# A change to a kernel

A Trainium2 kernel in Tile. Each change is traced through the code before it is run; then its result is given, and at the end why.

## The inputs

The reference program's inputs, by name, type and shape:

~~~text
L0_attn_x: float32 [2, 1024, 128]
L0_attn_ln_scale: float32 [128]
L0_attn_ln_bias: float32 [128]
L0_attn_wq: float32 [128, 128]
L0_attn_wk: float32 [128, 128]
L0_attn_wv: float32 [128, 128]
L0_ffn_gate_W: float32 [128, 8]
L0_ffn_W1: float32 [8, 128, 64]
L0_ffn_b1: float32 [8, 64]
L0_ffn_W2: float32 [8, 64, 128]
L0_ffn_b2: float32 [8, 128]
L0_ffn_Ws1: float32 [128, 64]
L0_ffn_bs1: float32 [64]
L0_ffn_Ws2: float32 [64, 128]
L0_ffn_bs2: float32 [128]
L0_ffn_route_scale: float32 []
L1_attn_Wq: float32 [128, 1024]
L1_attn_Wk: float32 [128, 512]
L1_attn_Wv: float32 [128, 512]
L1_attn_Wo: float32 [1024, 128]
L1_ffn_scale: float32 [128]
L1_ffn_gate_w: float32 [16, 128]
L1_ffn_gate_b: float32 [16]
L1_ffn_mlp1_w: float32 [16, 256, 128]
L1_ffn_mlp1_b: float32 [16, 256]
L1_ffn_mlp2_w: float32 [16, 128, 128]
L1_ffn_mlp2_b: float32 [16, 128]
~~~

## The kernel

This version passes the check below. Parts that the changes do not touch are left out, as marked.

~~~python
import math
from collections import Counter, defaultdict
from itertools import islice
from contextlib import ExitStack, contextmanager
import concourse.bass as bass
import concourse.tile as tile
from concourse import mybir
from concourse.masks import make_identity
F32 = mybir.dt.float32
F32R = mybir.dt.float32r
I32 = mybir.dt.int32
AF = mybir.ActivationFunctionType
ALU = mybir.AluOpType
AX = mybir.AxisListType
PE = mybir.EngineType.PE
PSUM = bass.MemoryType.PSUM
DRAM = bass.MemoryType.DRAM
D = 128
B = 2
T = 1024
NCHUNK = 4
CH = 512
TPC = 4
ORDER = """
# ... lines 25 to 28 left out
APART = (3, 7, 14, 15, 22, 23, 26, 27, 30, 31)
INV_SQRT_D = 1.0 / float(D) ** 0.5
def cols(t, w=128):
    return slice(t * w, (t + 1) * w)
def run(*gens):
    for g in gens:
        for _ in g:
            pass
class Side:
    def __init__(self, net=None):
        self.q = []
        self.net = net
    def add(self, gen):
        self.q.append(gen)
    def step(self, n=1):
        while n > 0 and self.q:
            with ExitStack() as ctx:
                if self.net is not None:
                    for ins in self.net.marks.values():
                        ctx.enter_context(self.net.tc.issue_after(ins.ins))
                if next(self.q[0], self) is self:
                    self.q.pop(0)
                else:
                    n -= 1
    def drain(self):
        while self.q:
            self.step()
class Net:
    def __init__(self, tc, aps):
        self.tc = tc
        self.nc = tc.nc
        self.a = aps
    def pool(self, ctx, name, bufs=1, space=None, side=None):
        kw = {} if space is None else {"space": space}
        if space is not DRAM:
            kw["reuse_waits"] = "tile"
        if side is not None:
            kw["side"] = side
        return ctx.enter_context(self.tc.tile_pool(name=name, bufs=bufs, **kw))
    def setup(self, ctx):
# ... lines 69 to 76 left out
        self.tok = self.pool(ctx, "tok", 2)
        self.hl = self.pool(ctx, "hl", 1)
        self.dram = self.pool(ctx, "dram", 2, DRAM)
        self.pst = self.pool(ctx, "pst", 3, PSUM)
        self.psy = self.pool(ctx, "psy", 1, PSUM)
        self.x = [self.const.tile([128, TPC, D], F32, name=f"x_{c}") for c in range(NCHUNK)]
        xin = self.a["x"].rearrange("(c t p) d -> c p t d", p=128, t=TPC)
# ... lines 84 to 86 left out
        self.ident = self.const.tile([128, 128], F32, name="ident")
        make_identity(nc, self.ident)
        ones = self.tok.tile([128, CH], F32, tag="xT", name="ones")
        nc.vector.memset(ones, 1.0)
        self.zero = self.const.tile([128, 1], F32, name="zero")
        nc.vector.memset(self.zero, 0.0)
        self.ones_r = self.const.tile([128, 128], F32R, name="ones_r")
        nc.vector.tensor_copy(self.ones_r, ones[:, 0:128])
        self.ones = ones
    def pt(self, shape, name):
        return self.pst.tile(shape, F32, tag="t", name=name)
    def rsqrt(self, v, n, name):
        nc = self.nc
        y = self.small.tile([128, n], F32, tag="rsy", name=f"rs_{name}")
        w = self.small.tile([128, n], F32, tag="rsw", name=f"rw_{name}", bufs=1)
        nc.vector.tensor_single_scalar(w.bitcast(I32), v.bitcast(I32), 1, ALU.logical_shift_right)
        nc.vector.tensor_scalar(y.bitcast(I32), w.bitcast(I32), -1.0, float(0x5F3759DF), ALU.mult, ALU.add)
        for _ in range(3):
            nc.vector.tensor_mul(w, y, y)
            nc.vector.scalar_tensor_tensor(w, w, -0.5, v, ALU.mult, ALU.mult)
            nc.vector.scalar_tensor_tensor(y, w, 1.5, y, ALU.add, ALU.mult)
        return y
    def stats(self, srcs, name):
        nc = self.nc
        n = len(srcs)
        st = self.small.tile([128, n, nc.vector.BN_STATS_DIM], F32, tag="bnst", name=f"bs_{name}", bufs=1)
        mv = self.small.tile([128, n, 2], F32, tag="bnmv", name=f"mv_{name}", bufs=2)
        for i, src in enumerate(srcs):
            nc.vector.bn_stats(st[:, i, :], src)
            nc.vector.bn_aggr(mv[:, i, :], st[:, i, :])
            if i % 2 == 1:
                yield
        return mv
    def layer_norm(self, dsts, srcs, name, mul=1.0, eps=1e-5):
        nc = self.nc
        n = len(srcs)
        mv = yield from self.stats(srcs, name)
        v = self.small.tile([128, n], F32, tag="rsv", name=f"rv_{name}")
# ... lines 125 to 133 left out
    def split(self, dst, src, lo=None):
        nc = self.nc
        k = nc.scalar.copy(dst[0], src)
        self.low_part = (lo or nc.vector).tensor_sub(dst[1], src, dst[0].bitcast(F32))
        return k
    def mm3(self, out, lhs, rhs, start=True, stop=True):
        for i, (l, r) in enumerate(((0, 0), (0, 1), (1, 0))):
            self.nc.tensor.matmul(out, lhsT=lhs[l], rhs=rhs[r], start=start and i == 0, stop=stop and i == 2)
    def transposes(self, dst, src):
        for t in range(TPC):
            self.nc.tensor.transpose(dst[:, cols(t)], src[:, t, :], self.ident)
    def attn0(self, ctx, cb, side_plan):
        nc, a = self.nc, self.a
        NG = 4
        wp = self.pool(ctx, "a0w")
        self.hot_r = wp.tile([128, CH], F32R, name="hot_r")
# ... lines 150 to 154 left out
        def weight(name):
            return [wp.tile([128, 128], F32, name=name)] + [
                wp.tile([128, 128], F32R, name=f"{name}{i}") for i in range(2)
            ]
        wq, wk_, wq0, wk0 = (weight(x) for x in ("wq", "wk", "wq0s", "wk0s"))
        wv = wp.tile([128, 128], F32, name="wv")
        lnT = wp.tile([128, 2], F32, name="lnT")
        hm = wp.tile([128, 5], F32, name="hmask")
        mexp = [wp.tile([128, TPC, 128], F32R, name=f"mexp{i}") for i in range(2)]
        id_r = [wp.tile([128, 128], F32R, name=f"id_r{i}") for i in range(2)]
        lnsb = wp.tile([128, 2, D], F32, name="lnsb")
# ... lines 166 to 178 left out
        KS = [big[b].tile([128, NG, T], F32R, name=f"KS_{b}") for b in range(B)]
        V = [[big[b].tile([128, 4, 16, 32], F32, name=f"V_{b}_{i}") for i in range(2)] for b in range(B)]
        scratch = {}
        for k, c in [(0, 0), (1, 0), (1, 1), (0, 1), (1, 2), (1, 3), (0, 2), (0, 3)]:
            scratch[c, k] = self.dram.tile([NG, 4, 32, CH], F32, tag="a0d", name=f"{'qk'[k]}d_{c}", bufs=8)
        def ones_rows(cks):
            for c, k in cks:
                nc.sync.dma_start(out=scratch[c, k][:, :, 24:32, :], in_=self.hot_r.bitcast(F32))
            yield
# ... lines 188 to 192 left out
        def constants():
            with behind("lo"):
                for b in range(B):
                    for i in range(2):
                        nc.gpsimd.memset(V[b][i][:, :, :, 8:9], 1.0)
                nc.gpsimd.tensor_copy(id_r[0], self.ident)
                nc.gpsimd.tensor_scalar_mul(id_r[1], self.ident, hm[:, 4:5])
            for x in mexp:
                nc.scalar.copy(x.rearrange("p t r -> p (t r)"), zero.to_broadcast([128, CH]))
            yield
        xns, xTs = {}, {}
        after = {}
        def behind(name):
            return self.tc.issue_after(after[name].ins)
        def ln_stats(cs):
            n = TPC * len(cs)
            st = self.small.tile([128, n, nc.vector.BN_STATS_DIM], F32, tag="bnst", name=f"bs_a0_{cs[0]}", bufs=1)
            mv = self.small.tile([128, n, 2], F32, tag="bnmv", name=f"mv_a0_{cs[0]}", bufs=2)
            for i, c in enumerate(cs):
                for t in range(TPC):
                    k = i * TPC + t
                    nc.vector.bn_stats(st[:, k, :], self.x[c][:, t, :])
                    nc.vector.bn_aggr(mv[:, k, :], st[:, k, :])
                yield mv
        def ln_scale(cs, mv):
            n = TPC * len(cs)
            v = self.small.tile([128, n], F32, tag="rsv", name=f"rv_a0_{cs[0]}")
            nc.vector.tensor_scalar(v, mv[:, :, 1], 1.000001, 1e-11, ALU.mult, ALU.add)
            rs = self.rsqrt(v, n, f"a0_{cs[0]}")
            nm = self.small.tile([128, n], F32, tag="rsn", name=f"rn_a0_{cs[0]}", bufs=2)
            after["nm"] = nc.vector.scalar_tensor_tensor(nm, mv[:, :, 0], -1.0, rs, ALU.mult, ALU.mult)
            for i, c in enumerate(cs):
                lnp[c] = (mv, rs, nm, i * TPC)
        lnp = {}
        def prep_xn(c, act=range(TPC)):
            mv, rs, nm, k = lnp[c]
            xn = xns[c] = self.tok.tile([128, TPC, D], F32, tag="xn", name=f"xn0_{c}")
            for t in range(TPC):
                src = self.x[c][:, t, :]
                j = slice(k + t, k + t + 1)
                if t in act:
                    self.marks["L"] = nc.scalar.activation(
                        xn[:, t, :], src, AF.Identity, bias=nm[:, j], scale=rs[:, j]
                    )
                else:
                    after["xn"] = nc.vector.tensor_scalar(xn[:, t, :], src, mv[:, k + t, 0:1], rs[:, j], ALU.subtract, ALU.mult)
            yield
        def prep_x0(c):
            tp = self.pt([128, CH], f"tp0_{c}")
            self.transposes(tp, xns[c])
            xT = self.tok.tile([128, CH], F32, tag="xT", name=f"xT0_{c}")
            xh = [self.hl.tile([128, CH], F32R, tag=f"fh{k}", name=f"xT{k}_{c}", bufs=3) for k in range(2)]
            self.marks["L"] = nc.scalar.activation(xh[0], tp, AF.Identity, bias=lnT[:, 1:2], scale=lnT[:, 0:1])
            nc.vector.tensor_scalar(xT, tp, lnT[:, 0:1], lnT[:, 1:2], ALU.mult, ALU.add)
            after["x"] = nc.vector.tensor_sub(xh[1], xT, xh[0].bitcast(F32))
            xTs[c] = (xT, xh)
            yield
        def prep_x(c, lo=None):
            tp = self.pt([128, CH], f"tp0_{c}")
            self.transposes(tp, xns[c])
            xT = self.tok.tile([128, CH], F32, tag="xT", name=f"xT0_{c}")
            self.marks["L"] = nc.scalar.activation(xT, tp, AF.Identity, bias=lnT[:, 1:2], scale=lnT[:, 0:1])
            yield
            xh = [self.hl.tile([128, CH], F32R, tag=f"fh{k}", name=f"xT{k}_{c}", bufs=3) for k in range(2)]
            self.marks["L"] = self.split(xh, xT, lo)
            after["lo"] = self.low_part
            xTs[c] = (xT, xh)
            yield
        def prep_q(c):
            p = self.pt([128, CH], f"pq_{c}")
            self.mm3(p, wq[1:], xTs[c][1])
            hl = [wk.tile([128, CH], F32R, tag=f"hl{k}", name=f"q{k}_{c}", bufs=4 - k) for k in range(2)]
            self.marks["L"] = self.split(hl, p)
            store(hl, (0, 0, 1), c, 0)
            if c == 0:
                loads.append((self.u0, lambda: qload(c)))
            yield
        def qload(c):
            if c > 0:
                QM[c] = wk.tile([128, NG, CH], F32R, tag="QM", name=f"QM_{c}")
            bands(QM[c], scratch[c, 0], 0 if c else 1)
        def banded(dst, w, c, k):
            p = self.pt([128, CH], f"pb{k}_{c}")
            for l, r in ((0, 0), (1, 0)):
                nc.tensor.matmul(p, lhsT=w[1 + l], rhs=xTs[c][1][r], start=l == 0, stop=False)
            return lambda: banded_low(p, dst, w, c, k)
        def banded_low(p, dst, w, c, k):
            nc.tensor.matmul(p, lhsT=w[1], rhs=xTs[c][1][1], start=False, stop=True)
            t = wk.tile([128, CH], F32R, tag="bt", name=f"bt{k}_{c}")
            self.marks["L"] = nc.scalar.activation(t, p, AF.Identity, bias=hm[:, 2 * k + 1 : 2 * k + 2], scale=hm[:, 2 * k : 2 * k + 1])
            after["b"] = nc.vector.tensor_sub(dst, p, t.bitcast(F32))
        def store(hl, order, c, k):
            d = scratch[c, k]
            for i, w in enumerate(order):
                self.marks["D"] = nc.sync.dma_start(out=d[:, :, 8 * i : 8 * i + 8, :], in_=hl[w].bitcast(F32))
            return d
        def bands(dst, d, g0):
            nc.sync.dma_start(out=dst[:, g0:].bitcast(F32), in_=d[g0:].rearrange("g j r t -> (j r) g t"))
        def prep_k(c):
            p = self.pt([128, CH], f"pk_{c}")
            self.mm3(p, wk_[1:], xTs[c][1])
            hl = [wk.tile([128, CH], F32R, tag=f"hl{k}", name=f"k{k}_{c}", bufs=4 - k) for k in range(2)]
            self.marks["L"] = self.split(hl, p)
            d = store(hl, (0, 1, 0), c, 1)
            (loads if c < 2 else late).append(
                (self.u0, lambda: bands(KS[c // 2][:, :, cols(c % 2, CH)], d, 1 if c < 2 else 0))
            )
            yield
        loads, late = [], []
        def prep_v(c):
            xT = xTs[c][0]
            p = self.pt([128, CH], f"pv_{c}")
            for t in range(TPC):
                nc.tensor.matmul(p[:, cols(t)], lhsT=xT[:, cols(t)], rhs=wv, start=True, stop=True)
            self.marks["L"] = nc.scalar.copy(
                V[c // 2][c % 2][:, :, :, 0:8], p.rearrange("p (t h d) -> p t h d", t=4, h=16)
            )
            yield
        def prep_res(c):
            xn = xns[c]
            with ExitStack() as ctx:
                ctx.enter_context(behind("lo"))
                nc.gpsimd.tensor_mul(xn, xn, lnsb[:, 0:1, :].to_broadcast([128, TPC, D]))
                nc.gpsimd.tensor_add(xn, xn, lnsb[:, 1:2, :].to_broadcast([128, TPC, D]))
                nc.gpsimd.tensor_add(self.x[c], self.x[c], xn)
            yield
        def prep_b(c, w, k, dst):
            banded(dst, w, c, k)()
            yield
        def weights0():
            with self.tc.issue_after(self.marks["D"].ins):
                self.ffn0_weights()
            yield
        QM = {}
        mxs = {}
        sts = []
        QX = {}
        def s_unit(n, t, h, pr):
            c, g = groups[n]
            if n not in mxs:
                mxs[n] = self.small.tile([128, 2, 4, TPC], F32, tag="mx", name=f"mx_{n}", bufs=3)
            ps = ps_s.tile([128, 2, CH], F32, tag="s", name=f"s_{n}_{t}_{h}_{pr}")
            for k in range(2):
                r = slice(32 * (2 * pr + k), 32 * (2 * pr + k) + 24)
                with ExitStack() as ctx:
                    if len(sts) > 5:
                        ctx.enter_context(self.tc.issue_after(sts[-5].ins))
                    self.last_s = nc.tensor.matmul(
                        ps[:, k, :], lhsT=QM[c][r, g, cols(t)], rhs=KS[c // 2][r, g, cols(h, CH)], start=True, stop=True
                    )
                if k == 0:
                    yield
            with behind("nm"):
                self.marks["V"] = nc.vector.tensor_reduce(
                    mxs[n][:, h, 2 * pr : 2 * pr + 2, t : t + 1], ps, AX.X, ALU.max, negate=True
                )
        def dense(ps, k):
            for _ in range(k):
                nc.tensor.matmul(ps, lhsT=self.ones_r, rhs=self.hot_r, start=True, stop=True)
        def s_finish(n):
            m = mxs.pop(n)
            x = mexp[n % 2]
            nc.vector.tensor_tensor(
                x.rearrange("p t (j r) -> p j t r", j=4)[:, :, :, 24], m[:, 0], m[:, 1], ALU.min
            )
            def row():
                c, g = groups[n]
                ps = self.pt([128, CH], f"qx_{n}")
                nc.tensor.matmul(ps, lhsT=id_r[1], rhs=QM[c][:, g, :], start=True, stop=False)
                for t in range(TPC):
                    nc.tensor.matmul(ps[:, cols(t)], lhsT=x[:, t, :], rhs=id_r[0], start=False, stop=t == 3)
                QX[n] = wk.tile([128, CH], F32R, tag="QX", name=f"QX_{n}", bufs=3)
                nc.scalar.copy(QX[n], ps)
            due[now[0] + 4].append(row)
        pairs = [None, None]
        sts.clear()
        def st_unit(n, kt, j, wide=False):
            c, g = groups[n]
            if j % 2 == 0:
                pairs[0] = ptp.tile([128, 2, CH], F32, tag="pt", name=f"pt_{n}_{kt}_{j}")
                pairs[1] = ps_s.tile([128, 2, CH], F32, tag="s", name=f"stw_{n}_{kt}_{j}") if wide else None
            e = pairs[0][:, j % 2, :]
            w = pairs[1]
            ps = self.pt([128, CH], f"st_{n}_{kt}_{j}") if w is None else w[:, j % 2, :]
            sts.append(
                nc.tensor.matmul(
                    ps, lhsT=KS[c // 2][32 * j : 32 * j + 25, g, cols(kt)], rhs=QX[n][32 * j : 32 * j + 25, :],
                    start=True, stop=True,
                )
            )
            if w is None:
                self.marks["A"] = nc.scalar.activation(e, ps, AF.Exp, scale=INV_SQRT_D)
            elif j % 2 == 1:
                self.marks["A"] = nc.scalar.activation(pairs[0], w, AF.Exp, scale=INV_SQRT_D)
            return e
        avs = {}
        def av_half(n, kt, i, es):
            c, g = groups[n]
            if (kt, i) == (0, 0):
                avs[n] = self.psy.tile([128, CH], F32, tag="y", name=f"av_{n}")
            q = cols(i, 256)
            def av(j):
                return nc.tensor.matmul(
                    avs[n][cols(j, 32), q], lhsT=V[c // 2][kt // 4][:, kt % 4, 4 * g + j, :], rhs=es[j][:, q],
                    start=kt == 0 and i == 0, stop=kt == 7 and i == 1, tile_position=(0, 32 * j),
                )
            if (kt, i) == (0, 0) and n % 4 == 0:
                dense(avs[n], BURST)
            first = av(3)
            with self.tc.issue_after(first.ins):
                for j in (2, 1, 0):
                    av(j)
        def av_finish(n):
            o = wk.tile([128, CH], F32, tag="avs", name=f"avs_{n}", bufs=1)
            nc.scalar.copy(o, avs.pop(n))
            due[now[0] + 5].append(lambda: av_add(n, o))
        def av_add(n, o):
            c, g = groups[n]
            tp = self.pt([128, CH], f"avt_{n}")
            for t in range(TPC):
                nc.tensor.transpose(tp[:, cols(t)], o[:, cols(t)], self.ident)
            tv = tp.rearrange("p (m e) -> p m e", e=32)
            rz = self.small.tile([128, 16], F32, tag="rz", name=f"rz_{n}")
            nc.vector.reciprocal(rz, tv[:, :, 8])
            ov = self.small.tile([128, 16, 8], F32, tag="ov", name=f"ov_{n}", bufs=1)
            nc.vector.tensor_mul(ov, tv[:, :, 0:8], rz.unsqueeze(2).to_broadcast([128, 16, 8]))
            self.nx[("a0", c)] += 1
            xs = self.x[c][:, :, cols(g, 32)]
            nc.gpsimd.tensor_add(xs, xs, ov.rearrange("p (t h) e -> p t (h e)", t=4))
        groups = [(c, g) for c in range(NCHUNK) for g in range(NG)]
        s_stream = [(n, t, h, pr) for n in range(16) for t in range(TPC) for h in range(2) for pr in range(2)]
        s_stream[:16] = [(0, t, h, pr) for h in range(2) for t in range(TPC) for pr in range(2)]
        t_stream = [(n, kt, j) for n in range(16) for kt in range(8) for j in range(4)]
        LEAD = 19
        BURST = 5
        AVLAG = 4
        hot = self.psy.tile([128, CH], F32, tag="y", name="hot")
        manual = self.tc.manual_schedule(engines={PE})
        manual.__enter__()
        dense(hot, 20)
        for mv in ln_stats((0,)):
            ln_scale((0,), mv)
        run(prep_xn(0, (1, 3)))
        st123 = ln_stats((1, 2, 3))
        with behind("xn"):
            next(st123)
        run(prep_x0(0))
        with behind("x"):
            next(st123)
            mv = next(st123)
        with self.tc.issue_after(self.marks["L"].ins):
            for w in (wk_, wq):
                self.split(w[1:], w[0], nc.gpsimd)
        dense(hot, 4)
        QM[0] = wk.tile([128, NG, CH], F32R, tag="QM", name="QM_0")
        low = [
            banded(QM[0][:, 0, :], wq0, 0, 0),
            banded(KS[0][:, 0, cols(0, CH)], wk0, 0, 1),
        ]
        for f in low:
            f()
        dense(hot, 8)
        with behind("b"), self.tc.issue_after(self.marks["L"].ins):
            ln_scale((1, 2, 3), mv)
            run(prep_xn(1))
        x1, x2, x3 = (prep_x(c, nc.gpsimd) for c in (1, 2, 3))
        lead = {
            0: (1, prep_k(0)),
            1: (2, prep_q(0)),
            2: (2, x1),
            3: (1, x1, prep_v(0), constants(), prep_res(0), prep_res(1)),
            4: (4,),
            5: (1, prep_b(1, wk0, 1, KS[0][:, 0, cols(1, CH)])),
            6: (1, prep_k(1), prep_xn(2)),
            7: (1, prep_v(1)),
            8: (1, prep_q(1)),
            9: (4, x2),
            10: (2, x2, prep_xn(3)),
            11: (1, prep_k(2)),
            12: (1, prep_q(2)),
            13: (2, x3),
            14: (2, x3, prep_res(2), prep_res(3)),
            15: (1, prep_k(3)),
            16: (1, prep_q(3)),
            17: (1, prep_v(2)),
            18: (1, prep_v(3)),
        }
        side = Side(self)
        def warm(k):
            with self.tc.issue_after(self.last_s.ins):
                dense(hot, k)
        def s_gen():
            for n, t, h, pr in s_stream:
                yield from s_unit(n, t, h, pr)
                if (t, h, pr) == (3, 1, 1):
                    s_finish(n)
                yield
        sg = s_gen()
        now = [0]
        due = defaultdict(list)
        def tick():
            for f in due.pop(now[0], ()):
                f()
            now[0] += 1
        at = defaultdict(list)
        for n in range(16):
            for i in range(16):
                at[32 * n + 3 + AVLAG + (2 * i + 2 if i < 8 else 2 * i)].append((n, i // 2, i % 2))
        with manual_end(manual):
            for u in range(2 * LEAD):
                next(sg)
                self.u0 = u
                if u % 2 == 1:
                    k, *gens = lead[u // 2]
                    for g in gens:
                        side.add(islice(g, 1))
                        side.drain()
                    warm(k)
                while loads and loads[0][0] + 3 <= u:
                    with self.tc.issue_after(self.marks["D"].ins):
                        loads.pop(0)[1]()
                tick()
            while loads:
                loads.pop(0)[1]()
            es = {}
            over = False
            plan = {24: weights0, **side_plan}
            u = 0
            while at or due:
                if u in (8, 136, 264):
                    qload(u // 128 + 1)
                if u in (40, 60):
                    late.pop(0)[1]()
                if u in plan:
                    side.add(plan[u]())
                if over:
                    if u % 2 == 0:
                        side.step(2 if u % 4 == 0 else 1)
                elif u % (4 if u < 160 else 10 if u < 300 else 6) == 2 and side.q:
                    side.step()
                if u == 160:
                    assert not side.q
                if u < 9 and u % 2 == 0:
                    warm(2)
                if u < len(t_stream):
                    es[t_stream[u]] = st_unit(*t_stream[u], over)
                over = next(sg, True) is True
                for n, kt, i in at.pop(u, ()):
                    av_half(n, kt, i, [es[n, kt, j] for j in range(4)])
                    if (kt, i) == (7, 1):
                        due[now[0] + 1].append(lambda n=n: av_finish(n))
                        if n == 7:
                            cb.close()
                tick()
                u += 1
            side.drain()
    def topk(self, sc, k, E, name):
        nc = self.nc
        n = sc.shape[1]
        idx = self.idx[:, 0:E].unsqueeze(1).to_broadcast([128, n, E])
        s1 = self.small.tile([128, n, 1], F32, tag="tk1", name=f"tk1_{name}")
        eq = self.small.tile([128, n, E], F32, tag="tk2", name=f"tk2_{name}", bufs=2)
        work = self.small.tile([128, n, E], F32, tag="tk3", name=f"tk3_{name}", bufs=2)
        sel = self.small.tile([128, n, E], F32, tag="tk4", name=f"tk4_{name}", bufs=2)
        first = self.small.tile([128, n, 1], F32, tag="tk5", name=f"tk5_{name}")
        for i in range(k):
            cur = sc if i == 0 else work
            m = first if i == 0 else s1
            nc.vector.tensor_reduce(m, cur, AX.X, ALU.max)
            nc.vector.tensor_tensor(eq, cur, m.to_broadcast([128, n, E]), ALU.is_equal)
            nc.vector.tensor_mul(eq, eq, idx)
            nc.vector.tensor_reduce(s1, eq, AX.X, ALU.max)
            nc.vector.tensor_tensor(eq, eq, s1.to_broadcast([128, n, E]), ALU.is_equal)
            if i + 1 < k:
                nc.vector.scalar_tensor_tensor(work, eq, -3.0e38, cur, ALU.mult, ALU.add)
            if i == 0:
                nc.vector.tensor_copy(sel, eq)
            else:
                nc.vector.tensor_add(sel, sel, eq)
            yield
        return sel, first
    def normalise(self, w, E, name):
        nc = self.nc
        n = w.shape[1]
        s = self.small.tile([128, n, 1], F32, tag="nrm", name=f"nrm_{name}")
        nc.vector.tensor_reduce(s, w[:, :, 0:E], AX.X, ALU.add)
        nc.vector.reciprocal(s, s)
        nc.vector.tensor_mul(w[:, :, 0:E], w[:, :, 0:E], s.to_broadcast([128, n, E]))
    def ffn0_weights(self):
        nc, a = self.nc, self.a
        wp = self.f0wp
        ld = nc.sync.dma_start
        self.f0gw = wp.tile([128, 8], F32, name="f0gw")
        self.f0w1 = [wp.tile([128, 576], F32, name="f0w1")] + [wp.tile([128, 576], F32R, name=f"f0w1{i}") for i in range(2)]
        self.f0b1 = wp.tile([128, 5], F32, name="f0b1")
        self.f0w2 = wp.tile([128, 5, 128], F32, name="f0w2")
        self.f0rs = wp.tile([128, 1], F32, name="f0rs")
        self.idx = self.const.tile([128, 16], F32, name="idx")
        ld(out=self.f0w1[0], in_=a["f0w1"])
        ld(out=self.f0gw, in_=a["f0gw"])
        ld(out=self.f0b1, in_=a["f0b1"])
        ld(out=self.f0w2, in_=a["f0w2"])
        ld(out=self.f0rs, in_=a["f0rs"].to_broadcast([128, 1]))
        ld(out=self.idx, in_=a["idx"].to_broadcast([128, 16]))
        self.split(self.f0w1[1:], self.f0w1[0], nc.gpsimd)
        self.f0st = {}
    def ffn0_front(self, *cs):
        nc = self.nc
        E = 8
        n = TPC * len(cs)
        name = f"f0_{cs[0]}"
        assert all(self.nx[("a0", c)] == 4 for c in cs)
        xls = [self.tok.tile([128, TPC, D], F32, tag="xn", name=f"f0xl_{c}") for c in cs]
        yield from self.layer_norm(
            [xl[:, t, :] for xl in xls for t in range(TPC)], [self.x[c][:, t, :] for c in cs for t in range(TPC)], name
        )
        def pt(shape, name):
            if self.psu is not None:
                return self.psu.tile(shape, F32, tag="v", name=name, bufs=1)
            return self.pt(shape, name)
        xTs, xhs = [], []
        for c, xl in zip(cs, xls):
            tp = pt([128, CH], f"f0tp_{c}")
            self.transposes(tp, xl)
            xT = self.tok.tile([128, CH], F32, tag="xT", name=f"f0T_{c}")
            nc.scalar.copy(xT, tp)
            xTs.append(xT)
            yield
        for c, xT in zip(cs, xTs):
            xh = [self.hl.tile([128, CH], F32R, tag=f"fh{k}", name=f"f0x{k}_{c}", bufs=3) for k in range(2)]
            self.split(xh, xT)
            xhs.append(xh)
            yield
        lg = pt([128, n, E], f"f0lg_{cs[0]}")
        for i, xT in enumerate(xTs):
            for t in range(TPC):
                nc.tensor.matmul(lg[:, TPC * i + t, :], lhsT=xT[:, cols(t)], rhs=self.f0gw, start=True, stop=True)
        sc = self.small.tile([128, n, E], F32, tag="f0sc", name=f"sc_{name}", bufs=2)
        nc.scalar.activation(sc, lg, AF.Exp, scale=-1.0)
        yield
        nc.vector.tensor_scalar(sc, sc, 1.0, None, ALU.add)
        nc.vector.reciprocal(sc, sc)
        nc.vector.tensor_scalar(sc, sc, self.f0rs, None, ALU.mult)
        yield
        sel, _ = yield from self.topk(sc, 2, E, name)
        g = self.small.tile([128, n, E + 1], F32, tag="f0g", name=f"g_{name}", bufs=2)
        nc.vector.memset(g[:, :, E : E + 1], 1.0)
        nc.vector.tensor_mul(g[:, :, 0:E], sc, sel)
        self.normalise(g, E, name)
        yield
        for i, c in enumerate(cs):
            gp = pt([E + 1, CH], f"f0gp_{c}")
            self.transposes(gp, g[:, TPC * i : TPC * i + TPC, :])
            gT = self.hl.tile([128, CH], F32, tag="fgT", name=f"f0gT_{c}", bufs=3)
            nc.scalar.copy(gT[64 : 65 + E], gp)
            gd = self.dram.tile([E, CH], F32, tag="f0gd", name=f"f0gd_{c}", bufs=4)
            nc.sync.dma_start(out=gd, in_=gT[64 : 64 + E])
            self.f0st[c] = (xhs[i], gT, gd)
            yield
    def ffn0_up(self, c):
        nc, wk = self.nc, self.f0k
        xh, gT, gd = self.f0st[c]
        gb = [wk.tile([128, CH], F32, tag="f0gb", name=f"f0gb_{c}_{f}", bufs=4) for f in range(4)]
        for e in range(8):
            nc.sync.dma_start(
                out=gb[e // 2][cols(e % 2, 64), :], in_=gd[e : e + 1, :].to_broadcast([64, CH])
            )
        hs = []
        for f in (4, 0, 1, 2, 3):
            m = 128 if f < 4 else 64
            if self.psu is None:
                p = self.pt([128, CH], f"f0p_{c}_{f}")
            else:
                p = self.psu.tile([128, CH], F32, tag="u", name=f"f0p_{c}_{f}", bufs=3)
            self.mm3(p[:m], [w[:, 128 * f : 128 * f + m] for w in self.f0w1[1:]], xh)
            h = gT if f == 4 else wk.tile([128, CH], F32, tag="f0h", name=f"f0h_{c}_{f}", bufs=6)
            nc.scalar.activation(h[:m], p[:m], AF.Gelu, bias=self.f0b1[:m, f : f + 1])
            if f < 4:
                (nc.gpsimd if f in (0, 2) else nc.vector).tensor_mul(h, h, gb[f])
            hs.append((h, m if f < 4 else 73, f))
            if self.early:
                yield
        self.f0st[c] = hs
        yield
    def ffn0_down(self, c):
        nc = self.nc
        hs = self.f0st.pop(c)
        whole = self.early
        if whole:
            y = self.psy.tile([128, TPC, D], F32, tag="y", name=f"f0y_{c}")
        for t in range(TPC):
            yt = y[:, t, :] if whole else self.pt([128, D], f"f0y_{c}_{t}")
            for h, m, f in hs:
                nc.tensor.matmul(yt, lhsT=h[:m, cols(t)], rhs=self.f0w2[:m, f, :], start=f == 4, stop=f == 3)
            if not whole:
                xt = self.x[c][:, t, :]
                nc.vector.tensor_add(xt, xt, yt)
                self.nx[("f0", c)] += 1
            yield
        if whole:
            nc.vector.tensor_add(self.x[c], self.x[c], y)
            self.nx[("f0", c)] += 4
        yield
    def attn1_weights(self, ctx):
        nc, a = self.nc, self.a
        wp = self.pool(ctx, "a1w", side="right")
        ld = nc.sync.dma_start
        self.cos = wp.tile([128, T], F32, name="cos")
        self.sin = wp.tile([128, T], F32, name="sin")
        self.cmask = wp.tile([128, CH], F32, name="cmask")
        self.bmask = wp.tile([4, 4, 1], F32, name="bmask")
        self.a1wq = [wp.tile([128, 1024], F32R, name=f"a1wq{i}") for i in range(2)]
        self.a1wk = [wp.tile([128, 512], F32R, name=f"a1wk{i}") for i in range(2)]
        self.a1wvo = [wp.tile([128, 4, 256], F32R, name=f"a1wvo{i}") for i in range(2)]
        for ws, nm, i in ((self.a1wk, "a1wk", 0), (self.a1wq, "a1wq", 0), (self.a1wq, "a1wq", 1)):
            raw = self.tok.tile([128, CH], F32, tag="xT", name=f"r_{nm}{i}")
            ld(out=raw, in_=a[nm][:, cols(i, CH)])
            yield
            self.split([w[:, cols(i, CH)] for w in ws], raw, nc.gpsimd)
            yield
        for kv in range(4):
            raw = self.tok.tile([128, CH], F32, tag="xT", name=f"r_wvo{kv}")
            ld(out=raw[:, 0:128], in_=a["a1wvT"][:, kv, :])
            ld(out=raw[:, 128:384].rearrange("p (h d) -> p h d", h=2), in_=a["a1wo"][:, 2 * kv : 2 * kv + 2, :])
            yield
            p = self.pt([128, 256], f"wvo_{kv}")
            nc.tensor.matmul(p, lhsT=raw[:, 0:128], rhs=raw[:, 128:384], start=True, stop=True)
            self.split([w[:, kv, :] for w in self.a1wvo], p)
            yield
        ld(out=self.cos, in_=a["cos"])
        ld(out=self.sin, in_=a["sin"])
        ld(out=self.cmask, in_=a["cmask"])
        ld(out=self.bmask, in_=a["bmask"])
        yield
    def attn1_pools(self, ctx):
        self.a1x = self.pool(ctx, "a1x", 1, side="right")
        self.a1p = self.pool(ctx, "a1p", 2, side="right")
        self.a1r = self.pool(ctx, "a1r", 2, side="right")
        self.a1k = self.pool(ctx, "a1wkp", 2, side="right")
        rp = self.pool(ctx, "a1rows", side="right")
        self.rows = [rp.tile([128, 4, 128], F32R, name=f"rows_{i}") for i in range(3)]
        self.four_r = rp.tile([128, 128], F32R, name="four_r")
        for r in self.rows:
            self.nc.gpsimd.memset(r.bitcast(F32), 0.0)
        self.nc.gpsimd.memset(self.four_r.bitcast(F32), 0.0)
        self.nc.gpsimd.tensor_copy(self.four_r[0:4], self.ones_r[0:4].bitcast(F32))
    def attn1_x(self, b):
        return [self.a1x.tile([128, 2, CH], F32R, tag=f"a1xT{k}", name=f"a1xT{k}_{b}") for k in range(2)]
    def attn1_front(self, b, xh, i):
# ... lines 742 to 744 left out
        xl = self.tok.tile([128, TPC, D], F32, tag="xn", name=f"a1xl_{c}")
# ... lines 746 to 753 left out
    def rope(self, dst, p, i, name):
        nc, wk = self.nc, self.a1r
        cs = cols(i, CH)
        A = wk.tile([128, CH], F32, tag="rA", name=f"rA_{name}", bufs=2)
        Bt = wk.tile([128, CH], F32, tag="rB", name=f"rB_{name}")
        nc.vector.tensor_mul(A, p, self.cos[:, cs])
        nc.vector.tensor_mul(Bt[0:64], p[64:128], self.sin[64:128, cs])
        nc.vector.tensor_mul(Bt[64:128], p[0:64], self.sin[0:64, cs])
        nc.gpsimd.tensor_add(A, A, Bt)
        nc.scalar.copy(dst[0], A)
        nc.gpsimd.tensor_sub(dst[1], A, dst[0].bitcast(F32))
    def attn1_proj(self, b, kv, xh):
        nc, pp = self.nc, self.a1p
        K = [pp.tile([128, T], F32R, tag=f"K{k}", name=f"K{k}_{b}_{kv}") for k in range(2)]
        Q = [pp.tile([128, 2, T], F32R, tag=f"Q{k}", name=f"Q{k}_{b}_{kv}") for k in range(2)]
        V = pp.tile([128, 8, 2, 129], F32, tag="V", name=f"V_{b}_{kv}")
# ... lines 770 to 794 left out
    def rows_apart(self, b, kv, qc):
        return 16 * b + 4 * kv + qc in APART
    def attn1_s(self, kvt, b, kv, qc, res):
        nc, wk = self.nc, self.a1k
        K, Q, V = kvt
        m = self.small.tile([128, 4], F32, tag="a1m", name=f"m_{b}_{kv}_{qc}")
        for t in range(2):
            qt = 2 * qc + t
            n = (qt + 1) * 128
            for h in range(2):
                col = m[:, 2 * h + t : 2 * h + t + 1]
                ini = -3.0e38
                for k0 in range(0, n, CH):
                    k1 = min(n, k0 + CH)
                    s = self.a1s.tile([128, CH], F32, tag="s", name=f"s_{b}_{kv}_{h}_{qt}_{k0}")
                    with ExitStack() as ctx:
                        if len(self.sts1) > 4:
                            ctx.enter_context(self.tc.issue_after(self.sts1[-4].ins))
                        nc.tensor.matmul(
                            s[:, 0 : k1 - k0], lhsT=Q[0][:, h, cols(qt)], rhs=K[0][:, k0:k1], start=True, stop=True
                        )
                    if k1 < n:
                        ini = self.small.tile([128, 1], F32, tag="pm", name=f"pm_{b}_{kv}_{h}_{qt}_{k0}")
# ... lines 818 to 826 left out
        if self.rows_apart(b, kv, qc):
            mb = wk.tile([128, 4, 128], F32, tag="mb", name=f"mb_{b}_{kv}_{qc}")
            nc.scalar.copy(mb[0:4, 0, :], tp)
            md = self.dram.tile([4, 128], F32, tag="a1md", name=f"md_{b}_{kv}_{qc}", bufs=4)
# ... lines 831 to 834 left out
            return
        r = self.rows[self.nx["rows"] % len(self.rows)]
        self.nx["rows"] += 1
        nc.vector.tensor_mul(r[0:4], self.bmask.to_broadcast([4, 4, 128]), tp.unsqueeze(1).to_broadcast([4, 4, 128]))
        res[(b, kv, qc)] = r
        yield
    def attn1_st(self, kvt, b, kv, qc, kt, mr):
        nc, wk = self.nc, self.a1k
        K, Q, V = kvt
        last = kt == 2 * qc + 1
        w = 128 if last else 256
        q0 = 2 * qc * 128 + 256 - w
        p = self.pt([128, 2, 256], f"st_{b}_{kv}_{qc}_{kt}")
        o = p[:, :, 256 - w :]
        apart = self.rows_apart(b, kv, qc)
        for i, (l, r) in enumerate(((0, 0), (0, 1), (1, 0))):
            k = nc.tensor.matmul(
                o, lhsT=K[l][:, cols(kt)], rhs=Q[r][:, :, q0 : q0 + w], start=i == 0, stop=apart and i == 2
            )
        self.sts1.append(k)
        self.marks["E"] = k
        mv = mr.rearrange("p (h t) q -> p h (t q)", h=2)[:, :, 256 - w :]
        if not apart:
            nc.tensor.matmul(o, lhsT=self.four_r, rhs=mv, start=False, stop=True)
        e = wk.tile([128, 2, 256], F32, tag="pt", name=f"pt_{b}_{kv}_{qc}_{kt}", bufs=4)
# ... lines 860 to 863 left out
        self.marks["A"] = k
        if kt >= 2 * qc:
            d = e[:, :, cols(kt - 2 * qc)]
            nc.gpsimd.affine_select(d, d, [[0, 2], [1, 128]], ALU.is_ge, 0.0, base=0, channel_multiplier=-1)
        return e
    def attn1_av(self, kvt, b, kv, qc, kt, e, acc):
        nc = self.nc
        V = kvt[2]
        for t in range(2):
            qt = 2 * qc + t
            if kt > qt:
                continue
            if kt == 0:
                if t == 0:
                    o = self.a1o.tile([128, CH], F32, tag="o", name=f"o_{b}_{kv}_{qt}")
                else:
                    o = self.psy.tile([128, CH], F32, tag="y", name=f"o_{b}_{kv}_{qt}")
                acc[t] = o[:, 0:258].rearrange("p (h d) -> p h d", h=2)
            for h in range(2):
                nc.tensor.matmul(
                    acc[t][:, h, :], lhsT=e[:, h, cols(t)], rhs=V[:, kt, h, :],
                    start=(kt == 0 and h == 0), stop=(kt == qt and h == 1),
                )
            if kt == qt:
                self.nx[("a1", 2 * b + qt // 4)] += 1
                rz = self.small.tile([128, 2, 1], F32, tag="a1rz", name=f"rz_{b}_{kv}_{qt}")
                nc.vector.reciprocal(rz, acc[t][:, :, 128:129])
                xt = self.x[2 * b + qt // 4][:, qt % 4, :]
                w = self.a1k.tile([128, 2, 128], F32, tag="fin", name=f"w_{b}_{kv}_{qt}", bufs=1)
# ... lines 893 to 896 left out
    def attn1(self, first, first_gen, xh, side_plan):
# ... lines 898 to 918 left out
        def s_stream():
            for b, kv, qc in units:
                need = 5 if qc < 2 else 10
                while pdone.get((b, kv), 0) < need:
                    next(ps)
                yield from self.attn1_s(kvts[(b, kv)], b, kv, qc, mres)
# ... lines 925 to 930 left out
        for u, (b, kv, qc) in enumerate(units):
            for g in side_plan.get(u, ()):
                extra.add(g())
            kvt = kvts[(b, kv)]
            while (b, kv, qc) not in mres:
                next(ss)
                lead += 1
            mr = mres.pop((b, kv, qc))
            acc = {}
            for kt in range(2 * qc + 2):
                e = self.attn1_st(kvt, b, kv, qc, kt, mr)
                step += 1
                while lead < 13 + step * 28 // 20:
# ... lines 944 to 950 left out
                extra.step()
                lag.append((kvt, b, kv, qc, kt, e, acc))
                if len(lag) > 1:
                    self.attn1_av(*lag.pop(0))
        for args in lag:
            self.attn1_av(*args)
        extra.drain()
    def ffn1_weights(self):
        nc, a = self.nc, self.a
        wp = self.f1wp
        E = 16
        ld = nc.sync.dma_start
        self.f1w1 = [wp.tile([128, E, 128], F32R, name=f"f1w1{i}") for i in range(2)]
        self.f1w2 = [wp.tile([128, E, 128], F32R, name=f"f1w2{i}") for i in range(2)]
        self.f1gw = wp.tile([128, E], F32, name="f1gw")
        self.f1gb = wp.tile([128, E], F32, name="f1gb")
        self.f1b1 = wp.tile([128, E], F32, name="f1b1")
        self.f1b2 = wp.tile([E, 128], F32, name="f1b2")
        self.f1sc = wp.tile([128, 1], F32, name="f1sc")
# ... lines 970 to 974 left out
        for nm, ws in (("f1w1", self.f1w1), ("f1w2", self.f1w2)):
            for q in range(4):
                raw = self.tok.tile([128, CH], F32, tag="xT", name=f"{nm}r{q}").rearrange("p (e i) -> p e i", e=4)
# ... lines 978 to 987 left out
    def ffn1_front(self, c):
        nc = self.nc
        E = 16
# ... lines 991 to 993 left out
        v = self.small.tile([128, 2 * TPC], F32, tag="f1v", name=f"f1v_{c}")
# ... lines 995 to 998 left out
        xl = self.tok.tile([128, TPC, D], F32, tag="xl", name=f"f1xl_{c}")
        tt = self.tok.tile([128, TPC, D], F32, tag="xn", name=f"f1tt_{c}")
# ... lines 1001 to 1009 left out
        xT = self.tok.tile([128, CH], F32, tag="xT", name=f"f1T_{c}")
        nc.scalar.mul(xT, tp, self.f1sc)
        yield
        xh = [self.hl.tile([128, CH], F32R, tag=f"fh{k}", name=f"f1x{k}_{c}", bufs=3) for k in range(2)]
# ... lines 1014 to 1018 left out
        g = self.small.tile([128, TPC, E], F32, tag="f1g", name=f"f1g_{c}", bufs=2)
# ... lines 1020 to 1033 left out
        gT = self.hl.tile([E, CH], F32, tag="fgT", name=f"f1gT_{c}", bufs=3)
        nc.scalar.copy(gT, gp)
        gd = self.dram.tile([E, CH], F32, tag="f1gd", name=f"f1gd_{c}", bufs=4)
# ... lines 1037 to 1039 left out
    def ffn1_back(self, c, wk, pu, out):
        nc = self.nc
        E = 16
        LAG = 7
# ... lines 1044 to 1046 left out
        def bcast(e):
            gb = wk.tile([128, CH], F32, tag="f1gb", name=f"f1gb_{c}_{e}", bufs=8)
            nc.sync.dma_start(out=gb, in_=gd[e : e + 1, :].to_broadcast([128, CH]))
            gbs.append(gb)
        for e in range(4):
            bcast(e)
        y = self.psy.tile([128, CH], F32, tag="y", name=f"f1y_{c}")
        nc.tensor.matmul(y, lhsT=self.f1b2, rhs=gT, start=True, stop=False)
        hs = []
        for e in range(E + LAG):
            if e + 4 < E:
                bcast(e + 4)
            if e < E:
                p = pu.tile([128, CH], F32, tag="u", name=f"f1p_{c}_{e}")
                self.mm3(p, [w[:, e, :] for w in self.f1w1], xh)
                f = wk.tile([128, CH], F32, tag="f", name=f"f1f_{c}_{e}", bufs=5)
# ... lines 1063 to 1066 left out
            if 0 <= d < E:
                fs = [wk.tile([128, CH], F32R, tag=f"fs{k}", name=f"f1s{k}_{c}_{d}", bufs=8) for k in range(2)]
                self.split(fs, hs[d], nc.gpsimd if d % 5 in (1, 3) and d < (E if c < 3 else 10) else nc.vector)
                hs[d] = fs
            d = e - LAG
# ... lines 1072 to 1074 left out
        yT = wk.tile([128, CH], F32, tag="f1yT", name=f"f1yT_{c}")
# ... lines 1076 to 1080 left out
        res = self.tok.tile([128, TPC, D], F32, tag="xl", name=f"res_{c}")
# ... lines 1082 to 1085 left out
def manual_end(manual):
    try:
        yield
    finally:
        manual.__exit__(None, None, None)
def interleave(main, *sides, ratio=1):
    s = Side()
    for g in sides:
        s.add(g)
    for _ in main:
        s.step(ratio)
    s.drain()
def held(net, gen):
    while True:
        with ExitStack() as ctx:
            for ins in net.marks.values():
                ctx.enter_context(net.tc.issue_after(ins.ins))
            if next(gen, gen) is gen:
                return
        yield
def later(gen, n):
    for _ in range(n):
        yield
    yield from gen
# ... lines 1110 to 1112 left out
    def dump():
        for c in range(NCHUNK):
            tc.nc.sync.dma_start(out=out[c], in_=n.x[c])
# ... lines 1116 to 1155 left out
                def front1():
                    xh[1] = n.attn1_x(1)
                    yield from n.attn1_front(1, xh[1], 0)
                    yield from n.attn1_front(1, xh[1], 1)
                def weights1():
                    cr.close()
                    n.f1wp = n.pool(c2, "f1w")
                    yield from n.ffn1_weights()
# ... lines 1164 to 1225 left out
def kernel(**inputs):
# ... lines 1227 to 1232 left out
    for k, v in arrays.items():
        aps[k] = nc.dram_tensor(f"in_{k}", v.shape, mybir.dt.from_np(v.dtype), kind="ExternalInput").ap()
    aps["out"] = nc.dram_tensor("out_0", (B * T, D), F32, kind="ExternalOutput").ap()
# ... lines 1236 to 1240 left out
~~~

## The check

Each version is built for the chip and then run in the instruction-level simulator with its race detector on. The run must end, and the outputs must be finite and agree with the reference within bounds. A version can fail by a data race, a semaphore race, a deadlock, NaN or inf, wrong values, a read of memory that it has not written, or a refusal by the build. The simulator fills memory that was never written with NaN and refuses most reads of bytes that still belong to an earlier tile. Tile gives a tile its slot at its first write; tiles of one tag take their slots in the order in which the code first writes them, while other ready work may be reordered; a deadlock over slots is found when the kernel is built. The race detector takes semaphore waits and drains, with what follows from them, as order. Queue order serves between TensorE's matmuls and transposes, except in the row-tile case below; on another engine it does not order a compute instruction's write after an earlier compute instruction's read, whatever the distance. It also counts as data races, when nothing orders them, two engines on one PSUM bank and 32-partition quadrant, reads included; two matmuls from different row tiles of one tiling mode into one bank and quadrant; and two Pool instructions in which different Q7 cores both read or both write the same 16 partitions, the cores being counted from each operand's start partition. A wait on an engine's compute instruction covers its earlier compute instructions. Most reads of SBUF or PSUM bytes last written under another tensor's name are refused, padding included.

## Change 1, to the kernel above

~~~diff
--- before.py
+++ after.py
@@ -388,15 +388,13 @@
         avs = {}
         def av_half(n, kt, i, es):
             c, g = groups[n]
-            if (kt, i) == (0, 0):
-                avs[n] = self.psy.tile([128, CH], F32, tag="y", name=f"av_{n}")
             q = cols(i, 256)
             def av(j):
                 return nc.tensor.matmul(
                     avs[n][cols(j, 32), q], lhsT=V[c // 2][kt // 4][:, kt % 4, 4 * g + j, :], rhs=es[j][:, q],
                     start=kt == 0 and i == 0, stop=kt == 7 and i == 1, tile_position=(0, 32 * j),
                 )
-            if (kt, i) == (0, 0) and n % 4 == 0:
+            if (kt, i) == (0, 0) and n % 8 == 0:
                 dense(avs[n], BURST)
             first = av(3)
             with self.tc.issue_after(first.ins):
@@ -537,6 +535,9 @@
                 if u < len(t_stream):
                     es[t_stream[u]] = st_unit(*t_stream[u], over)
                 over = next(sg, True) is True
+                if u % 32 == 7 and u < len(t_stream):
+                    avs[u // 32] = self.psy.tile([128, CH], F32, tag="y", name=f"av_{u // 32}")
+                    dense(avs[u // 32], 1)
                 for n, kt, i in at.pop(u, ()):
                     av_half(n, kt, i, [es[n, kt, j] for j in range(4)])
                     if (kt, i) == (7, 1):
~~~

### Trace

1. The diff by hunk.
 - `av_half` loses its `self.psy.tile(... tag="y")` allocation at `(kt, i) == (0, 0)`.
 - The BURST condition goes from `n % 4` to `n % 8`.
 - The main loop gains, at `u % 32 == 7`, a `psy` tile with tag "y" for `avs[u // 32]` and one `dense` matmul into it. Touched are the single "y" PSUM bank, `ones_r`, `hot_r` and the PE order.

2. When does the first av of group n come? `at[32 * n + 3 + AVLAG + ...]` with AVLAG 4 gives 32n+9 for i=0, 32n+23 for i=7 and i=8, and 32n+37 for i=15. The new tile is made at 32n+7. Group 0 gets u=7, group 8 gets u=263, and group 15 gets u=487, which is below 512. Each key therefore exists before `av_half` reads `avs[n]`.

3. Is the dense operand set legal? `dense` multiplies `ones_r` [128,128] F32R with `hot_r` [128,512] F32R into [128,512] F32. That is 2 KiB per partition, exactly one bank. Both operands already feed `dense(hot, 20)`. Legal.

4. Could the dense result leak into the av sums? It sets the written-bits of all four quadrants. Each `av(j)` at (0,0) has `start=True` and M=32 at quadrant j. The Trainium skill's PSUM page states that such a matmul clears the bits of the whole bank in the quadrants it writes. The i=0 half then overwrites, and the i=1 half (columns 256 to 511, `start=False`) meets clear bits and overwrites. No leak. The same holds where BURST no longer runs, n=4 and n=12.

5. Do consecutive groups overlap in the slot? At u=32n+37, `due[now[0] + 1]` receives `av_finish(n)`, and it runs in the tick of u=32n+38, which is 32(n+1)+6. The next tile is first written at 32(n+1)+7. For n=0 the copy is traced at u=38 and the tile for n=1 is written at u=39. The copy needs only av matmuls already traced, plus the `avs` buffer whose previous reader, `av_add(n-1)`, ran at 32n+11. This order holds by one unit, with no cycle.

6. What holds the slot before `avs[0]`? `self.psy = self.pool(ctx, "psy", 1, PSUM)` has one buffer, and `hot = self.psy.tile([128, CH], F32, tag="y", name="hot")` has the same tag. `hot` is first written by `dense(hot, 20)`, so it owns that slot. It is released only after its last accessor.

7. Which is the last accessor of `hot`? `warm(k)` calls `dense(hot, k)`. The lead loop calls it 19 times. The main loop has `if u < 9 and u % 2 == 0: warm(2)`, so it also runs at u=0, 2, 4, 6 and 8. The last write of `hot` is at u=8.

8. How did the earlier code order these? `avs[0]` was first written at u=9 in `av_half(0, 0, 0, ...)`, after `warm(2)` at u=8. All uses of `hot` lay before it. Now the new `dense(avs[0], 1)` is traced at u=7, one unit before that warm.

9. Can the scheduler move the u=8 warm ahead of the u=7 dense? Both are PE instructions, and `self.tc.manual_schedule(engines={PE})` is entered before `dense(hot, 20)` and left only by `manual_end`, after this loop. PE keeps the code's order. The u=7 dense needs the slot, the slot needs the release of `hot`, and the release depends on the u=8 `dense(hot, 2)`, which stands behind the u=7 dense on PE. The circle closes.

10. Is there a second slot? The new tile call passes no `bufs`, and neither does `hot`; the pool has 1. Nothing printed gives another buffer to tag "y".

11. Remaining place: other users of "y", such as `ffn0_down` with `self.early`. What `side_plan` holds is not printed, so nothing is taken from it. The circle above does not need it.

12. Weighing: the sums, the bits and the hand-over from group to group come out sound. The circle at u=7 and u=8 is certain on every schedule and is met while slots are assigned, before any value is computed. The forecast is a deadlock over the single "y" slot between `hot` and `avs[0]`, found when the kernel is built.

Verdict before the run: it deadlocks (chance of passing: 3 in 100).

### Result

The version deadlocked.

~~~text
DeadlockException: Deadlock detected!
Tile QM_2_1749 (needed by I-1750, InstDMACopy from kernel.py::290) is waiting for a slot of tag 'QM' of pool 'a0wk' (bufs=2); all of that tag's slots are held by QM_0_275, QM_1_676.
Tile r_a1wq1_3200 (needed by I-3201, InstDMACopy from kernel.py::710) is waiting for a slot of tag 'xT' of pool 'tok' (bufs=2); all of that tag's slots are held by r_a1wk0_2898, r_a1wq0_3066.
Tile av_0_674 (needed by I-675, InstMatmult from kernel.py::351) is waiting for a slot of tag 'y' of pool 'psy' (bufs=1); all of that tag's slots are held by hot_175.
If the tiles on a line above must be live at the same time, raise bufs= for their tag or give some of them another tag.
  line 1237, in kernel: with tile.TileContext(nc, schedule_with_timeline_sim=True) as tc:
~~~

## Trying a fix

Step 9 found it: the third line is that circle, `av_0_674` kept from its first write I-675 by `hot_175`, tag 'y', bufs=1. The QM and xT lines likely follow. The repair tried here traces the new write after the u=8 `warm(2)` and before u=9's `av_half`.

~~~diff
--- before.py
+++ after.py
@@ -536,5 +536,5 @@
                     es[t_stream[u]] = st_unit(*t_stream[u], over)
                 over = next(sg, True) is True
-                if u % 32 == 7 and u < len(t_stream):
+                if u % 32 == 8 and u < len(t_stream):
                     avs[u // 32] = self.psy.tile([128, CH], F32, tag="y", name=f"av_{u // 32}")
                     dense(avs[u // 32], 1)
~~~

At u=8 `warm(2)` stands above the new block, so every use of `hot` precedes the first write of `avs[0]`. Later tiles come at 32n+8: two units after the previous group's `av_finish` at 32n+6, one before `av_half` at 32n+9; the last is at 488, below 512. The clearing by `av(j)` is unchanged. The risk is another user of "y" in the unprinted `side_plan`, but the write now comes only one unit before its old place. Chance of passing: 93 in 100.

The patched version passed the check.

The pass confirms that the circle between `hot` and `avs[0]` is gone; the patched version was not run on a chip. The patch cures the fault and adds no order beyond the code's own. It gives up one unit of the early start, 32n+8 instead of 32n+7, in every group. Ending `warm(2)` at u=6 instead would cost one warm-up. No run tested the `n % 8` hunk alone.

## Why change 1 failed

The rule is in the code, one slot of "y" and a PE order fixed by `manual_schedule(engines={PE})`, and in the check's statement that a tile gets its slot at its first write. Every use of the holder on PE must then stand before the next tile's first write there. Before the change the write of `avs[0]` inside `av_half` at u=9 kept to that, since the last warm stood at u=8.

On a chip. The build stops while the instructions are being ordered, so no program exists and nothing reaches a chip.

The trace in hindsight. The forecast was right, and by the reported cause. Step 9 decided it; steps 6 to 8 supply the holder, the last warm and the old first write, and they recount correctly. The patched version's pass bears out step 4 in the simulator: the added `dense` in each group leaves the sums right. For step 5 it shows the hand-over at 32n+8.

To carry over. When a tile's first write is moved earlier, list every use that the tiles holding the slots of its tag still have after it, warm-up matmuls included. On an engine whose order is fixed to the code's, the build deadlocks if each of those holders has a use left behind the new write; with one slot, a single such use is enough.
